# A change to a kernel

A Trainium2 kernel in raw Bass. Each change is traced through the code before it is run; then its result is given, and at the end why.

## The inputs

The reference program's inputs, by name, type and shape:

~~~text
x: float32 [3125, 64]
src: int32 [53125]
dst: int32 [53125]
edge_attr_64: float32 [53125, 64]
edge_weight: float32 [53125]
node_vec1: float32 [3125, 1]
node_vec1_n2: float32 [3125, 1]
L1_gnn_qTrans: float32 [64, 64]
L1_gnn_kTrans: float32 [64, 64]
L1_gnn_vTrans: float32 [64, 64]
L2_gnn_W_self: float32 [64, 64]
L2_gnn_b_self: float32 [64]
L2_gnn_W_neigh: float32 [64, 64]
L2_gnn_b_neigh: float32 [64]
L3_gnn_ps_w: float32 [1, 64]
~~~

## The kernel

This version passes the check below. Parts that the changes do not touch are left out, as marked.

~~~python
import concourse.bass as bass
from concourse import mybir
from contextlib import ExitStack
F32, F16, BF16, I32 = mybir.dt.float32, mybir.dt.float16, mybir.dt.bfloat16, mybir.dt.int32
F8, I8 = mybir.dt.float8e4, mybir.dt.int8
SIZE = {F32: 4, I32: 4, F16: 2, BF16: 2, F8: 1, I8: 1}
ALU, ACT, AX = mybir.AluOpType, mybir.ActivationFunctionType, mybir.AxisListType
N, E, D = 3125, 53125, 64
P = 125
T = N // P
J = E // P
HEADS, HD = 4, D // 4
# ... lines 13 to 15 left out
K0, ALPHA, EPS = 10, 0.1, 1e-5
CJ = 25
ROUND = 12582912.0
L = 128
C = T + 1
Q = T * C
QT = -(-Q // L)
# ... lines 23 to 26 left out
NCH = -(-T // CH)
# ... lines 28 to 38 left out
KG = [14, 12]
SU = 5
# ... lines 41 to 46 stand in the diff
def graph_net(nc, x, src, dst, edge_attr, edge_weight, cj, ci,
              wq, wk, wv, w_self, b_self, w_neigh, b_neigh, ps_w, out):
    ctx = ExitStack()
    with ctx:
        def sb(name, shape, dt=F32):
            return ctx.enter_context(nc.sbuf_tensor(name, shape, dt))
        def sem(name):
# ... lines 54 to 65 stand in the diff
        h_room = sb("h_room", [L, C * M1])
# ... lines 67 to 73 stand in the diff
        part_room = sb("part_room", [L, 2 * Q])
        part = part_room[:, 0:2 * CH * L].bitcast(F16).rearrange("p (a e n) -> p a e n", a=2, e=2)
        sl_h = sb("sl_h", [L, Q], F16)
        dl_h = sb("dl_h", [L, Q], F16)
        sls_h = sb("sls_h", [L, Q], F16)
# ... lines 79 to 97 left out
        ones = sb("ones", [L, L])
        pair = sb("pair", [L, D], F16)
# ... lines 100 to 105 stand in the diff
        tops = sb("tops", [L, NTOP])
        fits = sb("fits", [L, NTOP])
# ... lines 108 to 110 left out
        class Carver:
            def __init__(self, at=0):
                self.at = at
            def __call__(self, shape, dt=F32):
# ... lines 115 to 117 left out
                words = -(-n * SIZE[dt] // 4)
# ... lines 119 to 132 left out
        own_last = adj_flat[:, T * N - P:T * N]
# ... lines 134 to 143 stand in the diff
        def adj_oh_words(g, e, n):
            at = (2 * g + e) * KG[0] * OW // 2
            return hl_room[:, at:at + n * OW // 2].bitcast(BF16)
        dst_words = [[adj_oh_words(g, 1, n) for g, n in enumerate(KG)],
                     [base_room[:, g * KG[0] * OW // 2:(g * KG[0] + n) * OW // 2].bitcast(BF16) for g, n in enumerate(KG)]]
        dst_oh = [[w.rearrange("p (a r b) -> p a r b", a=n // 2, b=2) for w, n in zip(dst_words[u], KG)] for u in range(2)]
        src_oh = [adj_oh_words(g, 0, n).rearrange("p (a r b) -> p a r b", a=n // 2, b=2) for g, n in enumerate(KG)]
        ohs_words = [xs_room[:, g * KG[0] * OW // 2:(g * KG[0] + n) * OW // 2].bitcast(BF16) for g, n in enumerate(KG)]
# ... lines 152 to 154 left out
        cv = Carver()
# ... lines 156 to 187 left out
        first_d, first_r, earlier, link_m = cv([P, P]), cv([P, P]), cv([P, P]), cv([P, P])
# ... lines 189 to 191 left out
        cv = Carver(runs_at)
        top_in, top_d = cv([P, NTOP]), cv([NTOP, NTOP])
        cv = Carver()
# ... lines 195 to 198 left out
        cv = Carver(node_end)
        hT2 = cv([D + 2, T, P])
        cv = Carver(node_end)
# ... lines 202 to 206 left out
        cv = Carver(node_end + T * 3 * D + T * P)
# ... lines 208 to 217 left out
        cv = Carver(arena.shape[1] - T * 2 * M1 - T * 3 * D - 8)
        edge_end = cv.at
        sums = cv([P, T, 2 * M1])
        parts = cv([P, T, 2, 3 * D], F16)
        cv = Carver()
        G1 = cv([L, 2, C, 3 * D])
        G1m = [cv([L, C, M1]), h_room[:, :].rearrange("p (c f) -> p c f", c=C)]
# ... lines 225 to 236 stand in the diff
        oht = [cv([L, C * L], F8) for _ in range(4)]
        assert cv.at >= wx_end
        kept_ohd = cv([L, (T + 1) // 2, CP * OW * 2], BF16)
        odd_words = [hl_room[:, CH2:2 * CH2].bitcast(BF16), base_room[:, :].bitcast(BF16)]
        odd_ohd = [w.rearrange("p (a r b) -> p a r b", a=CP, b=2) for w in odd_words]
# ... lines 242 to 247 left out
        ps = ctx.enter_context(nc.psum_tensor("ps", [L, 8, 512], F32))
# ... lines 249 to 257 left out
        class Sems(dict):
            def __missing__(self, name):
# ... lines 260 to 266 stand in the diff
                   "table_in": "rows_out", "g_ea_used": "turn_made", "g_free": "adj_used", "g_pool": "adj_mm", "g_pa_ready": "adj_taken"}
        S = Sems()
        block = ctx.enter_context(nc.Block())
        PASSES = ["deg"] + ["l0"] * K0 + ["l1", "l2", "l3"]
        WIDTH = {"deg": 1, "l0": D, "l1": M1, "l2": D, "l3": D}
        GROUPS = {"l1": [2] * (C // 2), "l2": [6, 6, 6, 8], "l3": [6, 6, 6, 8]}
# ... lines 273 to 276 left out
        CHUNKS = list(zip(ENDS_AT, ENDS_AT[1:]))
# ... lines 278 to 282 left out
        RING = 6
        OUT_PIECES = [(0, 14), (14, 20), (20, 23), (23, 24), (24, T)]
        BANKS = [0, 1, 6, 7]
        TURNED = [(0, 7), (7, HALF), (HALF, 20), (20, T)]
        MADE = {"l1": [(t, min(2, T - t)) for t in range(0, T, 2)], "l2": [(t, min(4, T - t)) for t in range(0, T, 4)]}
        MADE_BEFORE = {"l1": 0, "l2": len(MADE["l1"])}
        TURN = [(t, min(4, T - t)) for t in range(0, T, 4)]
        WAYS = "vavavav"
        PLAN = []
        for layer, per in (("l1", 2), ("l2", 4)):
            turned = [(layer + "_h", WAYS[g], a, n) for g, (a, n) in enumerate(TURN)]
# ... lines 294 to 313 left out
        def take(eng, me, layer, copy_h, use_x):
            for g, (name, owner, first, n) in enumerate(PLAN):
                if name == layer + "_h" and owner == me:
                    eng.wait_ge(S["bank_full"], g + 1)
                    copy_h(first, n, BANKS[g % len(BANKS)]).then_inc(S["taken_" + me], 1)
                if name == layer + "_x" and use_x is not None:
                    eng.wait_ge(S["bank_full"], g + 1)
# ... lines 321 to 324 left out
        def path(eng):
            eng.wait_ge(S["flag_ready"], 1)
            return eng.value_load(flag[0:1, 0:1], min_val=0, max_val=1)
        def one_hots_kept(eng):
            for u in range(2):
                for half in range(2):
                    eng.wait_ge(S[f"ohd_out{u}{half}"], 16 * ((T + 1 - u) // 2))
        LAST = 4
# ... lines 333 to 340 stand in the diff
            had = len(range(q, T, of)) if p == "l3" else 0
            return S[f"{name}{q}"], 16 * had + (t * 4 + (16 - 4 * (t % 4 if type(t) is int else q)))
        def tile_steps(eng, body, start=LAST, by=2):
            last = LAST
            for s in range(start):
                body(s, s % by, [k for k in range(last + 1) if k <= s])
            while (T - start) % by:
                body(start, start % by, range(last + 1))
                start += 1
            with eng.Fori(0, (T - start) // by) as i:
                for u in range(by):
# ... lines 352 to 357 stand in the diff
        @block.sync
        def _(sp):
# ... lines 360 to 376 left out
            sp.dma_start(psw[:, :], ps_w.rearrange("o f -> (o f)").partition_broadcast(P)).then_inc(S["par_in"], 16)
            sp.wait_ge(S["cleared"], 1)
            sp.dma_start(w_table.rearrange("(r q) c -> r (q c)", r=L), blank).then_inc(S["w_cleared"], 16)
            with nc.allow_non_contiguous_dma("node vectors of one column"):
# ... lines 381 to 383 left out
            for a, b in SPLIT:
# ... lines 385 to 406 stand in the diff
                    sp.dma_start(oht[q].bitcast(BF16), oht_table[bass.ds(d, 1)].rearrange("t p x -> p (t x)")).then_inc(S[f"oht_in{q}"], 16)
                def odd(d, q):
                    sp.dma_start(odd_words[q // 2], ohd_table[bass.ds(d, 1)].rearrange("t p x -> p (t x)")).then_inc(S[f"odd_in{q}"], 16)
                def kept(k):
                    sp.dma_start(kept_ohd[:, k], ohd_table[2 * k]).then_inc(S[f"kept{kept_part(k)}"], 16)
                def body(d, q, on):
                    if 0 in on and not (type(d) is int and d < 4):
                        sp.wait_ge(S[p + "_gath"], (d - 1) * ng)
                        turned(d, q)
                    if 3 in on and q % 2 == 0 and not (type(d) is int and d < 8):
                        sp.wait_ge(S[p + "_scat"], d - 4)
                        odd(d - 3, (q + 1) % 4)
# ... lines 419 to 437 left out
            with sp.If(way < 1):
                sp.wait_ge(S["par_in"], 160)
                sp.dma_start(psw[:, :], b_self.partition_broadcast(P)).then_inc(S["biases_in"], 16)
                sp.dma_start(bias_n[:, :], b_neigh.partition_broadcast(P)).then_inc(S["biases_in"], 16)
# ... lines 442 to 444 left out
                def keep_one_hots(d, u, at):
                    for half in range(2):
                        a = sum(KG[:half]) * OW
                        sp.wait_ge(S["adj_oh"], at + (2 * half + 2))
                        sp.dma_start(ohd_table[bass.ds(d, 1), :, a:a + KG[half] * OW].rearrange("t p x -> p (t x)"), dst_words[u][half]
                                     ).then_inc(S[f"ohd_out{u}{half}"], 16)
                with sp.Fori(0, T // 2) as i:
# ... lines 452 to 500 stand in the diff
                sp.wait_ge(S["l2_scat"], T + 2)
# ... lines 502 to 506 left out
            with sp.Else():
# ... lines 508 to 518 left out
                sp.wait_ge(S["table_ready"], K0 + 1)
                sp.dma_start(kv_table.rearrange("(t p) f -> p t f", p=P), kvs[:, :, D:]).then_inc(S["table_in"], 16)
                sp.dma_start(g_table.rearrange("(t p) f -> p t f", p=P), kvs[:, :, 0:D]).then_inc(S["table_in"], 16)
                sp.wait_ge(S["table_ready"], K0 + 2)
                sp.dma_start(g_table.rearrange("(t p) f -> p t f", p=P), h[:, :, :]).then_inc(S["table_in"], 16)
                sp.wait_ge(S["table_ready"], K0 + 3)
# ... lines 525 to 527 left out
        def _(pool):
            pool.memset(psw2[:, :], 0.0).then_inc(S["psw2_clear"], 1)
            pool.iota(iota_i, pattern=[[1, Q]], base=0, channel_multiplier=0).then_inc(S["pool_step"], 1)
            pool.iota(lane_i[:, :], pattern=[[0, 1]], base=0, channel_multiplier=1).then_inc(S["pool_step"], 1)
# ... lines 532 to 608 left out
        def _(act):
# ... lines 610 to 616 left out
            def edge_layer(p):
                groups = GROUPS[p]
                ng = len(groups)
                if p == "l1":
                    act.sem_inc(S["l1_rows"], ng)
# ... lines 622 to 624 left out
                def body(s, q, on):
# ... lines 626 to 650 left out
                    elif 2 in on:
                        act.wait_ge(S[p + "_low"], s - 1)
                        for m in range(BY_VEC, ng):
                            act.wait_ge(S[p + "_gath"], (s - 2) * ng + (2 * ng + m + 1))
                            for k in range(groups[m]):
                                c = sum(groups[:m]) + k
                                last = act.activation(msgf[:, par, c, :], ps[:, bank_of(m, q), k * D:(k + 1) * D], ACT.Copy,
                                                      scale=wsl[:, bass.ds((s - 2) * C + c, 1), 0 if p == "l2" else 1])
# ... lines 659 to 663 left out
                    if 4 in on:
# ... lines 665 to 668 left out
                        else:
                            act.activation(sums2[:, bass.ds(s - 4, 1), :], ps[0:P, RING + par, 0:2 * D].unsqueeze(1), ACT.Copy,
                                           scale=(coef if p == "l2" else norm)[:, bass.ds(s - 4, 1)]).then_inc(S[p + "_sums"], 1)
                tile_steps(act, body, *((LAST, 2) if p == "l1" else (5, 4)))
# ... lines 673 to 711 left out
            way = path(act)
# ... lines 713 to 718 stand in the diff
                act.wait_ge(S["combined"], i * (2 * NCH) + (n + 1))
                w = width(c) * P
                act.activation(part[:, n % 2, 0, 0:w], ps[:, c, 0:w], ACT.Copy, scale=1 / PSCALE).then_inc(S["part_high"], 1)
            with act.If(way < 1):
                act.activation(ident_h, ident[:, :], ACT.Copy).then_inc(S["turn_in"], 1)
                act.activation(rep2[:, :, :], iota_h[:, 0:OW].unsqueeze(2).to_broadcast([L, OW, 2]), ACT.Copy).then_inc(S["rep_ready"], 1)
# ... lines 725 to 731 left out
                for tab, tab_s in ((sl_h, sls_h), (dl_h, dls_h)):
# ... lines 733 to 735 left out
                    act.activation(by_src[:, :, T], by_tile[:, T, :], ACT.Copy).then_inc(S["turn_in"], 1)
                act.sem_inc(S["adj_taken"], 7)
                with act.Fori(0, T) as d:
# ... lines 739 to 743 left out
                    act.activation(adj[:, T - 1, bass.ds(d * P, P)], ps[0:P, 6, 0:P], ACT.Copy)
                    act.activation(spill[:, bass.ds(d, 1), :].rearrange("p s d -> p (s d)"), ps[0:P, 6, P:2 * P], ACT.Copy).then_inc(S["adj_taken"], 1)
# ... lines 746 to 767 stand in the diff
                    act.activation(h_pairT[:, a:b, :], turned_ps(g, b - a), ACT.Copy).then_inc(S["turned_a"], 1)
# ... lines 769 to 776 left out
                def last_high(c):
                    a, b = CHUNKS[c]
# ... lines 779 to 785 stand in the diff
                for c in range(NCH - 2):
                    chunk(K0 // 2 - 1, 1, c + 1)
                    if c == NCH - 3:
                        chunk(K0 // 2 - 1, 1, NCH - 1)
# ... lines 790 to 823 left out
                for a, b in ENDS:
                    act.activation(parts2[:, a:b, 0, :], h[:, a:b, :], ACT.Copy, scale=fits[0:P, TOP_CJ:TOP_CJ + 1]).then_inc(S["last_high"], 1)
# ... lines 826 to 848 left out
        def _(vec):
# ... lines 850 to 906 left out
            def gather_aggregate(p):
# ... lines 908 to 910 left out
                with vec.Fori(0, J) as j:
# ... lines 912 to 914 left out
                    vec.tensor_copy(idx_s, there[:, bass.ds(j, 1)]).then_inc(S["idx_ready"], 1)
# ... lines 916 to 921 left out
                        vec.tensor_copy(msg[:, 0:D], rows[:, 0:D]).then_inc(S["msg_ready"], 1)
                    if p == "l2":
                        vec.tensor_scalar(msg[:, 0:D], rows[:, 0:D], g_w[:, bass.ds(j, 1)], None, ALU.mult).then_inc(S["msg_ready"], 1)
                    if p == "l3":
                        vec.tensor_scalar(msg[:, 0:D], rows[:, 0:D], g_pa[:, bass.ds(j, 1)], None, ALU.mult).then_inc(S["msg_ready"], 1)
                    if p == "l1":
# ... lines 928 to 933 left out
                        vec.tensor_tensor(msg[:, 0:D].rearrange("p (a d) -> p a d", a=HEADS),
                                          rows[:, D:].rearrange("p (a d) -> p a d", a=HEADS),
                                          msg[:, D:M1].unsqueeze(2).to_broadcast([P, HEADS, HD]), ALU.mult).then_inc(S["msg_ready"], 1)
# ... lines 937 to 961 left out
            def edge_layer(p, chain):
                ng = len(GROUPS[p])
                if p == "l1":
                    vec.sem_inc(S["l1_val"], 2)
# ... lines 966 to 989 stand in the diff
                    if 3 in on:
                        vec.wait_ge(S["l1_high"], s - 2)
                        vec.scalar_tensor_tensor(msg1[:, 1 - par, :, M1:], msg1[:, 1 - par, :, 0:M1], HSCALE, G1m[1 - par],
                                                 ALU.mult, ALU.subtract).then_inc(S["l1_low"], 1)
                    if 2 in on:
                        vec.wait_ge(S["l1_exp"], s - 1)
                        vec.wait_ge(S["l1_low"], s - 1)
                        vec.tensor_tensor(G1m[par][:, :, 0:D].rearrange("p c (a d) -> p c a d", a=HEADS),
                                          G1[:, par, :, D:2 * D].rearrange("p c (a d) -> p c a d", a=HEADS),
                                          exps.unsqueeze(3).to_broadcast([L, C, HEADS, HD]), ALU.mult
                                          ).then_inc(S["l1_val"], 1)
                def layer23(s, q, on):
                    par = q % 2
                    if 2 in on:
                        vec.wait_ge(S[p + "_low"], s - 1)
                        c = 0
                        for m, n in enumerate(GROUPS[p][:BY_VEC]):
                            vec.wait_ge(S[p + "_gath"], (s - 2) * ng + (2 * ng + m + 1))
# ... lines 1008 to 1109 left out
            step(vec.scalar_tensor_tensor(tmp_j, place[:, :, 0], float(Q), place[:, :, 1], ALU.mult, ALU.add))
            step(vec.tensor_copy(slot_i[:, :], tmp_j))
            vec.scalar_tensor_tensor(place[:, :, 1], first_t, -float(C), place[:, :, 1], ALU.mult, ALU.add)
            step(vec.scalar_tensor_tensor(place[:, :, 2], s_l, 128.0, d_l, ALU.mult, ALU.add))
# ... lines 1114 to 1119 stand in the diff
            vec.sem_inc(S["flag_ready"], 1)
            way = path(vec)
# ... lines 1122 to 1136 left out
            with vec.If(way < 1):
# ... lines 1138 to 1219 left out
                def one_hots(d, half, u, out=None):
                    c, n = sum(KG[:half]), KG[half]
                    vec.tensor_tensor(src_oh[half], nodes(n), pairs(sl_h[:, bass.ds(d * C + c, n)], n), ALU.is_equal).then_inc(S["adj_oh"], 1)
                    if out is not None:
                        vec.wait_ge(S[f"ohd_out{u}{half}"], out)
                    vec.tensor_tensor(dst_oh[u][half], nodes(n), pairs(dl_h[:, bass.ds(d * C + c, n)], n), ALU.is_equal).then_inc(S["adj_oh"], 1)
# ... lines 1226 to 1245 left out
                vec.reciprocal(rdeg[:, :], deg[:, :])
# ... lines 1247 to 1253 stand in the diff
                for c in range(NCH):
# ... lines 1255 to 1272 left out
                def new_nodes(i, n):
# ... lines 1274 to 1276 left out
                    turned = ps[0:P, 7, 0:k * D].rearrange("p (t f) -> p t f", t=k)
                    to = h_new[:, 0:k, :]
# ... lines 1279 to 1283 left out
                    vec.tensor_tensor(to, to, base[:, t, :], ALU.add).then_inc(S["g_step"], 1)
                    vec.wait_ge(S["g_step"], i * (4 * NCH) + (2 * n + 1))
                    vec.tensor_copy(hl[0:P, 1 - u, t, 0:D], to).then_inc(S["g_step"], 1)
# ... lines 1287 to 1289 left out
                def scatter_one_hots(t, half):
                    c, n = sum(KG[:half]), KG[half]
                    vec.wait_ge(S[f"ohs_out{half}"], t * 16 + 16)
                    vec.tensor_tensor(ohs_half[half], nodes(n), pairs(sls_h[:, t * C + c:t * C + c + n], n), ALU.is_equal
# ... lines 1294 to 1305 stand in the diff
                        n = u * NCH + c
# ... lines 1307 to 1312 left out
                        if (it, c) in STAGES:
                            k = STAGES.index((it, c))
                            gather_one_hots(k // 2, k % 2)
# ... lines 1316 to 1323 stand in the diff
                    if a == 0:
# ... lines 1325 to 1329 left out
                def last_sums(c):
# ... lines 1331 to 1337 stand in the diff
                def last_centre(c):
                    a, b = CHUNKS[c]
                    vec.wait_ge(S["sums_read"], (K0 - 1) * NCH + c + 2)
# ... lines 1341 to 1358 left out
                def turned_nodes(n, g):
                    a, b = TURNED[g]
# ... lines 1361 to 1367 stand in the diff
                for c in range(NCH - 3):
                    low_sums(K0 // 2 - 1, NCH + c + 1)
# ... lines 1370 to 1396 left out
                for j, (t, n) in enumerate(MADE["l1"]):
                    low_qkv(t, n, 4 + j % 4, j + 1).then_inc(S["made_taken"], 1)
# ... lines 1399 to 1488 left out
        def _(pe):
            passes = [0]
            def gather_aggregate(p):
# ... lines 1492 to 1497 left out
                with pe.Fori(0, J) as j:
                    pe.wait_ge(S["msg_ready"], b + 1 + j)
# ... lines 1500 to 1515 left out
            def edge_layer(p, n_parts):
                groups = GROUPS[p]
                ng = len(groups)
                w = 3 * D if p == "l1" else D
                m1 = 2 * M1 if p == "l1" else 2 * D
# ... lines 1521 to 1542 stand in the diff
                        pe.wait_ge(*arrived(p, "oht_in", q, t))
# ... lines 1544 to 1558 left out
                def scatter1(t, par):
                    pe.wait_ge(S[f"l1_ohd{par}"], t * 8 + (16 - 8 * par))
                    pe.wait_ge(S["l1_low"], t + 3)
                    pe.wait_ge(S["l1_sums"], t + 1)
                    for k in range(C):
                        last = pe.matmul(ps[:, RING + par, 0:m1], ohd[par][:, k // 2, :, k % 2], msg1[:, par, k, :],
                                         start=(k == 0), stop=(k == C - 1))
                    last.then_inc(S["l1_scat"], 1)
                def scatter23(t, q, pair_no):
                    par = q % 2
                    if par:
                        pe.wait_ge(*arrived(p, "odd_in", q, t))
                        words = odd_ohd[q // 2]
                    else:
# ... lines 1573 to 1575 left out
                        words = kept_ohd[:, bass.ds(pair_no, 1)].rearrange("p k (a r b) -> p (k a) r b", a=CP, b=2)
                    pe.wait_ge(S[p + "_low"], t + 3)
                    pe.wait_ge(S[p + "_sums"], t + 1)
                    for k in range(C):
# ... lines 1580 to 1592 stand in the diff
                        scatter23(s - 4, q, pair_no)
                    c = 0
                    for m, n in enumerate(groups):
                        if 1 in on:
# ... lines 1597 to 1603 stand in the diff
            pe.wait_ge(S["psw2_in"], 32)
# ... lines 1605 to 1615 left out
            def edge_dot(g):
# ... lines 1617 to 1620 left out
                for k in range(n):
                    block = first + k
                    w = min(L, CJ * D - block * L)
                    at = CJ - 1 - 2 * block
# ... lines 1625 to 1648 left out
            with pe.If(way < 1):
# ... lines 1650 to 1700 left out
                def adjacency_tile(d, u):
                    def degree(k):
                        half, at = (0, k) if k < KG[0] else (1, k - KG[0])
                        return pe.matmul(ps[:, 7, bass.ds(d, 1)], dst_oh[u][half][:, at // 2, :, at % 2], ones_b[:, :], start=(k == 0), stop=(k == C - 1))
                    k = 0
                    for g, n in enumerate(AG):
                        pe.wait_ge(S["adj_taken"], d * 7 + (g + 1))
                        for j in range(n):
                            half, at = (0, k) if k < KG[0] else (1, k - KG[0])
# ... lines 1710 to 1721 left out
                with pe.Fori(0, T // 2) as i:
                    for u in range(2):
                        adjacency_tile(i * 2 + u, u)
# ... lines 1725 to 1738 stand in the diff
                    pe.wait_ge(S["sums_read"], n + 1)
# ... lines 1740 to 1744 left out
                def iteration(n, u, first):
                    for c in range(NCH):
                        at, w = CHUNKS[c][0] * P, width(c) * P
                        pe.wait_ge(S["mains_taken"], n + (c + 1))
                        for s in range(T):
                            if c == 0 and s in ENDS_AT:
                                if s == ENDS_AT[NCH // 2] and not first:
                                    combine(n + (-1), (u + 1 + NCH - 1) % 2, NCH - 1)
                                pe.wait_ge(S["hl_ready"], n + (ENDS_AT.index(s) + 1))
                            last = pe.matmul(ps[:, c, 0:w], hl[0:P, u, s, :], adj[:, s, at:at + w],
                                             start=(s == 0), stop=(s == T - 1))
                        last.then_inc(S["mains"], 1)
# ... lines 1757 to 1764 left out
                def node_inputs(layer, n):
                    for g, (a, b) in enumerate(TURNED):
# ... lines 1767 to 1772 left out
                        last.then_inc(S["pair_turned"], 1)
                    if n == 0:
                        pe.wait_ge(S["sums_read"], K0 * NCH + 1)
                    w = 3 * D if layer == "l1" else 2 * D
                    for j, (t, k) in enumerate(MADE[layer]):
# ... lines 1778 to 1782 left out
                        for i in range(k):
                            to = ps[0:P, 4 + j % 4, i * w:(i + 1) * w]
# ... lines 1785 to 1829 left out
~~~

## The check

Each version is built for the chip and then run in the instruction-level simulator with its race detector on. The run must end, and the outputs must be finite and agree with the reference within bounds. A version can fail by a data race, a semaphore race, a deadlock, NaN or inf, wrong values, a read of memory that it has not written, or a refusal by the build. The simulator fills memory that was never written with NaN and refuses most reads of bytes that still belong to an earlier tile. The race detector takes semaphore waits and drains, with what follows from them, as order. Queue order serves between TensorE's matmuls and transposes, except in the row-tile case below; on another engine it does not order a compute instruction's write after an earlier compute instruction's read, whatever the distance. It also counts as data races, when nothing orders them, two engines on one PSUM bank and 32-partition quadrant, reads included; two matmuls from different row tiles of one tiling mode into one bank and quadrant; and two Pool instructions in which different Q7 cores both read or both write the same 16 partitions, the cores being counted from each operand's start partition. A wait on an engine's compute instruction covers its earlier compute instructions. Most reads of SBUF or PSUM bytes last written under another tensor's name are refused, padding included.

## Change 1, to the kernel above

~~~diff
--- before.py
+++ after.py
@@ -41,6 +41,8 @@
 OW = L
 CP = C // 2
 CH2 = CP * L
+QG = 5
+CQ = QG * L // 2
 TOP_W, TOP_CJ, TOP_N, TOP_S, NTOP = 3, 4, 5, 6, 7
 HALF = (T + 1) // 2
 SPLIT = [(0, 120), (120, P)]
@@ -54,12 +56,12 @@
             return ctx.enter_context(nc.semaphore(name))
         g_table = nc.dram_tensor("g_table", [N, D], F32).ap()
         kv_table = nc.dram_tensor("kv_table", [N, 2 * D], F32).ap()
-        slot_rows = nc.dram_tensor("slot_rows", [2, Q * L], BF16).ap()
-        lane_rows = nc.dram_tensor("lane_rows", [Q * L // 2], BF16).ap()
+        lane_rows = nc.dram_tensor("lane_rows", [2, Q * L // 2], BF16).ap()
         w_table = nc.dram_tensor("w_table", [L * Q, 2], F32).ap()
         ohd_table = nc.dram_tensor("ohd_table", [T, L, CP * OW * 2], BF16).ap()
         ohs_table = nc.dram_tensor("ohs_table", [T, L, CP * OW * 2], BF16).ap()
         oht_table = nc.dram_tensor("oht_table", [T, L, CH2], BF16).ap()
+        kvt_table = nc.dram_tensor("kvt_table", [T, L, CH2], BF16).ap()
         edge_place = nc.dram_tensor("edge_place", [E, 3], F32).ap()
         xs_room = sb("xs_room", [L, KG[0] * OW])
         xs = xs_room[0:P, 0:T * D].rearrange("p (t f) -> p t f", t=T)
@@ -67,7 +69,7 @@
         h = h_room[0:P, 0:T * D].rearrange("p (t f) -> p t f", t=T)
         h_new = sb("h_new", [P, CH, D])
         turn_row = h_room[:, 0:CH2 // 2].bitcast(BF16).rearrange("p (u x) -> p u x", u=2)
-        turn_one = h_room[:, CH2 // 2:CH2].bitcast(BF16).rearrange("p (u x) -> p u x", u=2)
+        kv_row = h_room[:, CH2 // 2:CH2].bitcast(BF16).rearrange("p (u x) -> p u x", u=2)
         base_room = sb("base_room", [L, C * D])
         base = base_room[0:P, 0:T * D].rearrange("p (t f) -> p t f", t=T)
         hl_room = sb("hl_room", [L, 2 * KG[0] * OW])
@@ -100,6 +102,7 @@
         ones_b = sb("ones_b", [L, 1], BF16)
         lane_i = sb("lane_i", [L, 1], I32)
         lane = sb("lane", [L, 1])
+        lane_neg = lane_i[:, :].bitcast(F32)
         iota_h = sb("iota_h", [L, OW], F16)
         rep2 = sb("rep2", [L, OW, 2], F16)
         flag = sb("flag", [1, 1], I32)
@@ -134,10 +137,8 @@
         spill = xs_room[0:P, :].bitcast(F16)[:, 0:T * P].rearrange("p (d n) -> p d n", d=T)
         hl = hl_room[:, 0:2 * T * D].bitcast(F16).rearrange("p (a t f) -> p a t f", a=2, t=T)
         last_pair = hl[0:P, 0]
-        rowbc = hl_room[:, 0:C * L].bitcast(BF16).rearrange("p (e n) -> p e n", e=2)
-        rowT = [hl_room[:, a:a + QT * L // 2].bitcast(dt)[:, 0:QT * L].rearrange("p (c r) -> p c r", c=QT)
-                for a, dt in ((2 * KG[0] * OW // 2, I8), (2 * KG[0] * OW // 2 + QT * L // 2, BF16),
-                              (4 * KG[0] * OW // 2 - QT * L // 2, BF16))]
+        rowT = [hl_room[:, a:a + QT * L // 4].bitcast(I8)[:, 0:QT * L].rearrange("p (c r) -> p c r", c=QT)
+                for a in (2 * KG[0] * OW // 2, 2 * KG[0] * OW // 2 + QT * L // 4)]
         dls_h = part_room[:, 2 * Q - Q // 2:].bitcast(F16)
         ident_h = xs_room[:, T * D:T * D + L // 2].bitcast(F16)
         wsl = part_room[:, :].rearrange("p (q c) -> p q c", c=2)
@@ -225,12 +226,11 @@
         logit, exps = cv([L, C, HEADS]), cv([L, C, HEADS])
         msg1 = cv([L, 2, C, 2 * M1], F16)
         prod = base_room[:, :].rearrange("p (c f) -> p c f", c=C)
-        ohT = cv([P, 2, 2, C * L], BF16)
-        ohd_words = cv([L, 2, CP * OW * 2], BF16)
+        kv_words = cv([L, QG, CH2], BF16)
+        q_words = cv([L, 2, C, CQ], BF16)
+        ohd_words = hl_room[:, 0:CP * OW * 2].bitcast(BF16).rearrange("p (g x) -> p g x", g=2)
         ohd = [ohd_words[:, g].rearrange("p (a r b) -> p a r b", a=CP, b=2) for g in range(2)]
-        more_rows = cv([L, 2, C * L], BF16)
         assert cv.at <= edge_end
-        rows_l1 = [rowbc, more_rows]
         cv = Carver()
         msgf = cv([L, 2, C, D])
         msg2 = cv([L, 2, C, 2 * D], F16)
@@ -260,7 +260,7 @@
                 self[name] = self[GENERAL[name]] if name in GENERAL else sem(name)
                 return self[name]
         GENERAL = {"gen_step": "fast_step", "qk_step": "l1_step", "logit_ready": "l1_logit", "expd": "l1_exp",
-                   "g_ea_in0": "l1_row00", "g_ea_in1": "l1_row01", "idx_ready": "l1_first", "msg_ready": "l1_ohT",
+                   "g_ea_in0": "kv_oh0", "g_ea_in1": "kv_oh1", "idx_ready": "kv_oh2", "msg_ready": "kv_made",
                    "hit_ready": "l1_gath", "scattered": "l1_scat", "acc_taken": "l1_sums", "g_in": "place_back",
                    "table_ready": "l1_rows", "g_second": "l1_agg", "ones_rows": "made_full", "taken_a": "made_taken",
                    "taken_v": "pair_turned", "bank_full": "pair_low", "gathered0": "l1_val", "gathered1": "l1_low", "gathered2": "l1_high",
@@ -333,8 +333,9 @@
         KEPT = [0, 1, 2, 4]
         def kept_part(k):
             return sum(k >= a for a in KEPT) - 1
-        ROOMS = 2
         SPREAD = 2
+        STAGES = [(it, c) for it in range(K0 - 1) for c in range(NCH) if c != NCH - 2 and (it < K0 - 2 or c < 2)]
+        assert len(STAGES) == 2 * T
         def bank_of(m, q):
             return m + 4 if m < SPREAD and q % 2 else m
         def arrived(p, name, q, t, of=4):
@@ -352,6 +353,14 @@
                     body(i * by + (start + u), (start + u) % by, range(last + 1))
             for s in range(T, T + last):
                 body(s, s % by, [k for k in range(last + 1) if s - k < T])
+        def ten_steps(eng, body):
+            for c in range(QG):
+                body(0, c, [k for k in range(LAST + 1) if k <= c])
+            with eng.Fori(0, (T - QG) // (2 * QG)) as i:
+                for c in range(QG, 3 * QG):
+                    body(i, c, range(LAST + 1))
+            for c in range(T, T + LAST):
+                body(0, c, [k for k in range(LAST + 1) if c - k < T])
         def quad_steps(eng, body):
             for s in range(T + LAST):
                 body(s, s % 4, [k for k in range(LAST + 1) if 0 <= s - k < T], (s - 4) // 2)
@@ -385,22 +394,34 @@
                 sp.dma_start(edge_place.rearrange("(p j) c -> p (j c)", p=P)[a:b], place[a:b].rearrange("p j c -> p (j c)")
                              ).then_inc(S["place_out"], 16)
             way = path(sp)
-            def load_rows():
-                sp.sem_inc(S["l1_ohT"], ROOMS)
-                sp.sem_inc(S["l1_first"], ROOMS)
-                def row(room, tab, d):
-                    return sp.dma_start(room, slot_rows[tab - 1, bass.ds(d * (C * L), C * L)].partition_broadcast(L))
-                def body(d, par, on):
-                    if 0 in on:
-                        for e, tab in enumerate((1, 2)):
-                            sp.wait_ge(S["l1_first" if e == 0 else "l1_ohT"], d + 1)
-                            row(rows_l1[e][:, par], tab, d).then_inc(S[f"l1_row{e}{par}"], 16)
-                    if 4 in on:
-                        sp.wait_ge(S["l1_scat"], d - 3)
-                        sp.dma_start(ohd_words[:, par], ohs_table[bass.ds(d - 4, 1)].rearrange("t p x -> p (t x)")
-                                     ).then_inc(S[f"l1_ohd{par}"], 16)
-                tile_steps(sp, body)
-                sp.wait_ge(S["l1_ohT"], T + ROOMS)
+            def load_layer1():
+                ng = len(GROUPS["l1"])
+                def kv(t):
+                    sp.dma_start(kv_words[:, t % QG], kvt_table[t]).then_inc(S[f"kv_oh{t % QG}"], 16)
+                def q_group(t):
+                    par = t // QG % 2
+                    with nc.allow_non_contiguous_dma("the columns of five source tiles"):
+                        sp.dma_start(q_words[:, par, 0:T], oht_table[:, :, t * L // 2:(t + QG) * L // 2].rearrange("d p x -> p d x")
+                                     ).then_inc(S[f"q_oh{par}"], 16)
+                        sp.dma_start(q_words[:, par, T].rearrange("p (t x) -> p t x", t=QG),
+                                     oht_table[t:t + QG, :, T * L // 2:C * L // 2].rearrange("t p x -> p t x")
+                                     ).then_inc(S[f"q_oh{par}"], 16)
+                sp.wait_ge(S["mains"], K0 * NCH)
+                kv(0)
+                q_group(0)
+                kv(1)
+                kv(2)
+                sp.wait_ge(S["pair_turned"], len(TURNED))
+                for s in range(T + 3):
+                    if 2 <= s < T + 2:
+                        sp.wait_ge(S["l1_gath"], (s + 1) * ng)
+                    if s + 3 < T:
+                        kv(s + 3)
+                    if s % QG == 1 and s + QG - 1 < T:
+                        q_group(s + QG - 1)
+                    if s >= 3:
+                        sp.wait_ge(S["l1_scat"], s - 2)
+                        sp.dma_start(ohd_words[:, (s - 3) % 2], ohs_table[s - 3]).then_inc(S[f"l1_ohd{(s - 3) % 2}"], 16)
             def load_one_hots(p):
                 ng = len(GROUPS[p])
                 def turned(d, q):
@@ -452,49 +473,56 @@
                     for u in range(2):
                         keep_one_hots(i * 2 + u, u, i * 8 + u * 4)
                 keep_one_hots(T - 1, 0, (T - 1) * 4)
-                for e in range(3):
+                for e in range(2):
                     full = Q // L
-                    words = L if e else L // 2
-                    to, turned = (slot_rows[e - 1], rowT[e]) if e else (lane_rows, rowT[e].bitcast(BF16))
+                    words = L // 2
+                    to, turned = lane_rows[e], rowT[e].bitcast(BF16)
                     sp.wait_ge(S["rowT_ready"], 2 * e + 2)
                     sp.dma_start(to[0:full * L * words].rearrange("(c q r) -> q c r", q=L, r=words),
                                  turned[:, 0:full, :]).then_inc(S["rows_out"], 16)
                     sp.dma_start(to[full * L * words:Q * words].rearrange("(q r) -> q r", r=words),
                                  turned[0:Q - full * L, full, :]).then_inc(S["rows_out"], 16)
-                sp.wait_ge(S["rows_out"], 96)
+                sp.wait_ge(S["rows_out"], 64)
                 sp.wait_ge(S["base_ready"], 1)
                 sp.wait_ge(S["hl_ready"], NCH)
                 sp.wait_ge(S["weights_split"], 1)
                 sp.dma_start(dl_h[D:2 * D, 0:10 * D], dl_h[0:D, 0:10 * D]).then_inc(S["weights_both"], 16)
-                def turn_half(t, half):
-                    sp.dma_start(turn_row[:, half], lane_rows[bass.ds(t * CH2 + half * (CH2 // 2), CH2 // 2)].partition_broadcast(L)
-                                 ).then_inc(S[f"turn_in{half}"], 16)
-                def keep_half(t, half):
+                def row_half(room, e, t, half, name):
+                    sp.dma_start(room[:, half], lane_rows[e, bass.ds(t * CH2 + half * (CH2 // 2), CH2 // 2)].partition_broadcast(L)
+                                 ).then_inc(S[f"{name}{half}"], 16)
+                def keep_half(room, table, t, half, name):
+                    sp.dma_start(table[bass.ds(t, 1), :, half * (CH2 // 2):(half + 1) * (CH2 // 2)].rearrange("t p x -> p (t x)"),
+                                 room[:, half]).then_inc(S[f"{name}{half}"], 16)
+                def stage(t, half, more):
                     a = sum(KG[:half]) * OW
+                    sp.wait_ge(S["kv_made"], t * 2 + (half + 1))
+                    keep_half(kv_row, kvt_table, t, half, "kv_out")
                     sp.wait_ge(S["turn_made"], t * 2 + (half + 1))
-                    sp.dma_start(oht_table[bass.ds(t, 1), :, half * (CH2 // 2):(half + 1) * (CH2 // 2)].rearrange("t p x -> p (t x)"),
-                                 turn_one[:, half]).then_inc(S[f"turn_out{half}"], 16)
+                    keep_half(turn_row, oht_table, t, half, "turn_out")
+                    if more:
+                        sp.wait_ge(S[f"kv_out{half}"], t * 16 + 16)
+                        row_half(kv_row, 1, t + 1, half, "kv_in")
                     sp.wait_ge(S["ohs_made"], t * 2 + (half + 1))
                     sp.dma_start(ohs_table[bass.ds(t, 1), :, a:a + KG[half] * OW].rearrange("t p x -> p (t x)"), ohs_words[half]
                                  ).then_inc(S[f"ohs_out{half}"], 16)
-                turn_half(0, 0)
+                    if more:
+                        sp.wait_ge(S[f"turn_out{half}"], t * 16 + 16)
+                        row_half(turn_row, 0, t + 1, half, "turn_in")
+                for half in range(2):
+                    row_half(kv_row, 1, 0, half, "kv_in")
+                    row_half(turn_row, 0, 0, half, "turn_in")
                 with sp.Fori(0, T - 1) as t:
-                    turn_half(t, 1)
-                    keep_half(t, 0)
-                    turn_half(t + 1, 0)
-                    keep_half(t, 1)
-                turn_half(T - 1, 1)
-                keep_half(T - 1, 0)
-                keep_half(T - 1, 1)
+                    for half in range(2):
+                        stage(t, half, True)
                 for half in range(2):
-                    sp.wait_ge(S[f"turn_out{half}"], 16 * (T + 1))
+                    stage(T - 1, half, False)
                 for half in range(2):
+                    sp.wait_ge(S[f"turn_out{half}"], 16 * T)
+                    sp.wait_ge(S[f"kv_out{half}"], 16 * T)
                     sp.wait_ge(S[f"ohs_out{half}"], 16 * (T + 1))
                 for a, b in SPLIT:
                     sp.dma_start(xs[a:b, :, :], x.rearrange("(t p) f -> p t f", p=P)[a:b]).then_inc(S["x_back"], 16)
-                sp.wait_ge(S["rows_out"], 96)
-                sp.wait_ge(S["pair_turned"], len(TURNED))
-                load_rows()
+                load_layer1()
                 one_hots_kept(sp)
                 sp.wait_ge(S["l1_agg"], 1)
                 load_one_hots("l2")
@@ -713,6 +741,17 @@
             def turned_h(layer, to, x):
                 take(act, "a", layer, lambda t, n, b: act.activation(
                     to[0:D, t:t + n, :], ps[0:D, b, 0:n * P].rearrange("p (t n) -> p t n", t=n), ACT.Copy), x)
+            def destination_one_hots(t, half):
+                row = kv_row[:, half]
+                act.wait_ge(S[f"kv_in{half}"], t * 16 + 16)
+                act.activation(row.bitcast(F8), row.bitcast(I8), ACT.Abs, bias=lane_neg[:, :], saturate=False).then_inc(S["kv_step"], 1)
+                act.wait_ge(S["kv_step"], t * 2 + (half + 1))
+                act.activation(row.bitcast(F8), row.bitcast(F8), ACT.Relu, scale=-1.0, bias=1.0, saturate=False).then_inc(S["kv_made"], 1)
+            def chunk_and_stage(it, c):
+                chunk(it // 2, it % 2, c)
+                if (it, c) in STAGES:
+                    k = STAGES.index((it, c))
+                    destination_one_hots(k // 2, k % 2)
             def chunk(i, u, c):
                 n = u * NCH + c
                 act.wait_ge(S["mains"], i * (2 * NCH) + (n + 1))
@@ -746,22 +785,21 @@
                 std_of_var(2)
                 act.wait_ge(S["ohd_out00"], 16 * ((T + 1) // 2))
                 act.wait_ge(S["ohd_out01"], 16 * ((T + 1) // 2))
-                for e in range(3):
+                for e in range(2):
                     for hlf in range(2):
                         act.wait_ge(S["rowT_ps"], 2 * e + hlf + 1)
                         n = min(4, QT - 4 * hlf)
                         for c in range(4 * hlf, 4 * hlf + n):
                             k = min(L, Q - c * L)
                             last = act.activation(rowT[e][0:k, c, :], ps[0:k, 2 * e + hlf, (c % 4) * L:(c % 4 + 1) * L], ACT.Copy,
-                                                  bias=0.0 if e else 1.0)
+                                                  bias=1.0)
                         last.then_inc(S["rowT_ready"], 1)
                 act.wait_ge(S["g_ready"], 1)
                 one_hots_kept(act)
                 act.activation(base, h, ACT.Copy, scale=ALPHA).then_inc(S["base_ready"], 1)
-                with act.Fori(0, K0 // 2 - 1) as i:
-                    for u in range(2):
-                        for c in range(NCH):
-                            chunk(i, u, c)
+                for it in range(K0 - 2):
+                    for c in range(NCH):
+                        chunk_and_stage(it, c)
                 def turned_nodes(n, g):
                     a, b = TURNED[g]
                     act.wait_ge(S["pair_turned"], 4 * n + g + 1)
@@ -779,7 +817,7 @@
                     act.wait_ge(S["h_half"], c + 1)
                     act.activation(last_pair[:, a:b, 0:D], h[:, a:b, :], ACT.Copy).then_inc(S["pair_high"], 1)
                 for c in range(NCH):
-                    chunk(K0 // 2 - 1, 0, c)
+                    chunk_and_stage(K0 - 2, c)
                 act.wait_ge(S["x_back"], 32)
                 act.activation(ident_h, ident[:, :], ACT.Copy).then_inc(S["ident_back"], 1)
                 chunk(K0 // 2 - 1, 1, 0)
@@ -966,24 +1004,14 @@
                 else:
                     vec.sem_inc(S[p + "_rows"], BY_VEC)
                 vec.sem_inc(S[p + "_low"], 2)
-                def ohT_of(s, par, e):
-                    if e == 0:
-                        vec.wait_ge(S["l1_gath"], s * ng + ng)
-                    vec.wait_ge(S[f"l1_row{e}{par}"], s * 8 + (16 - 8 * par))
-                    vec.tensor_scalar(ohT[:, par, e], rows_l1[e][0:P, par], lane[0:P, :], None, ALU.is_equal
-                                      ).then_inc(S["l1_ohT" if e else "l1_first"], 1)
                 def layer1(s, par, on):
                     if 2 in on:
                         vec.wait_ge(S["l1_rows"], (s - 1) * ng + ng)
                         vec.tensor_tensor(prod, G1[:, par, :, 0:D], G1[:, par, :, 2 * D:], ALU.mult).then_inc(S["l1_step"], 1)
-                    if 0 in on:
-                        ohT_of(s, par, 0)
                     if 2 in on:
                         vec.wait_ge(S["l1_step"], (s - 2) * 2 + 1)
                         vec.tensor_reduce(logit.rearrange("p c a -> p (c a)"),
                                           prod.rearrange("p c (a d) -> p (c a) d", a=HEADS), AX.X, ALU.add).then_inc(S["l1_step"], 1)
-                    if 0 in on:
-                        ohT_of(s, par, 1)
                     if 2 in on:
                         vec.wait_ge(S["l1_step"], (s - 2) * 2 + 2)
                         vec.tensor_scalar(logit, logit, bound[:, 0:1], bound[:, 1:2], ALU.max, ALU.min).then_inc(S["l1_logit"], 1)
@@ -1114,6 +1142,7 @@
             vec.sem_inc(S["sums_in"], 1)
             vec.tensor_copy(lane[:, :], lane_i[:, :])
             step(vec.tensor_copy(iota_h[:, :], iota_i[:, 0:OW]))
+            vec.tensor_scalar(lane_neg, lane[:, :], -1.0, -1.0, ALU.mult, ALU.add)
             vec.wait_ge(S["sums_ps"], 3)
             step(vec.tensor_scalar(flag[:, :], ps[0:1, 2, 0:1], 1.0, None, ALU.min))
             vec.wait_ge(S["w_cleared"], 16)
@@ -1247,7 +1276,7 @@
                 step(vec.reciprocal(norm[:, :], std[:, :]))
                 fast(vec.tensor_scalar(coef[:, :], norm[:, :], GSCALE, None, ALU.mult))
                 one_hots_kept(vec)
-                vec.wait_ge(S["rowT_ps"], 6)
+                vec.wait_ge(S["rowT_ps"], 4)
                 fast(vec.memset(part[:, :, :, CH * P:], 0.0))
                 vec.sem_inc(S["mains_taken"], NCH)
                 vec.sem_inc(S["sums_read"], 1)
@@ -1294,12 +1323,10 @@
                                       ).then_inc(S["ohs_made"], 1)
                 def gather_one_hots(t, half):
                     vec.wait_ge(S[f"turn_in{half}"], t * 16 + 16)
-                    vec.wait_ge(S[f"turn_out{half}"], t * 16 + 16)
-                    vec.tensor_scalar(turn_one[:, half].bitcast(F8), turn_row[:, half].bitcast(I8), -1.0, lane[:, :], ALU.add, ALU.is_equal,
+                    vec.tensor_scalar(turn_row[:, half].bitcast(F8), turn_row[:, half].bitcast(I8), -1.0, lane[:, :], ALU.add, ALU.is_equal,
                                       saturate=False).then_inc(S["turn_made"], 1)
                 for half in range(2):
                     vec.sem_inc(S[f"ohs_out{half}"], 16)
-                    vec.sem_inc(S[f"turn_out{half}"], 16)
                 def iteration(it, at, stages):
                     i, u = it // 2, it % 2
                     for c in range(NCH):
@@ -1316,8 +1343,6 @@
                             scatter_one_hots(k // 2, k % 2)
                         if c in at:
                             stages(*at[c])
-                STAGES = [(it, c) for it in range(K0 - 1) for c in range(NCH) if c != NCH - 2 and (it < K0 - 2 or c < 2)]
-                assert len(STAGES) == 2 * T
                 def wide(tab, a, b):
                     return tab[:, a:b].unsqueeze(2).to_broadcast([P, b - a, D])
                 def rest_of_last(a, b):
@@ -1331,7 +1356,8 @@
                     a, b = CHUNKS[c]
                     if c == 0:
                         for half in range(2):
-                            vec.wait_ge(S[f"turn_out{half}"], 16 * (T + 1))
+                            vec.wait_ge(S[f"turn_out{half}"], 16 * T)
+                            vec.wait_ge(S[f"kv_out{half}"], 16 * T)
                     vec.wait_ge(S["combined"], (K0 - 1) * NCH + c + 3)
                     vec.tensor_tensor(h[:, a:b, :], ps[0:P, 7, 0:(b - a) * D].rearrange("p (t f) -> p t f", t=b - a), wide(rstd, a, b), ALU.mult
                                       ).then_inc(S["sums_read"], 1)
@@ -1361,7 +1387,7 @@
                     vec.wait_ge(S["pair_turned"], 4 * n + g + 1)
                     vec.tensor_copy(h_pairT[:, a:b, :], turned_ps(g, b - a)).then_inc(S["turned_v"], 1)
                 low_sums(0, 0)
-                vec.wait_ge(S["rows_out"], 96)
+                vec.wait_ge(S["rows_out"], 64)
                 for it in range(K0 - 2):
                     iteration(it, {}, None)
                 iteration(K0 - 2, {NCH - 3: (0, ENDS_AT[NCH - 3]), NCH - 1: (ENDS_AT[NCH - 3], T)}, rest_of_last)
@@ -1521,22 +1547,27 @@
                 pe.sem_inc(S[p + "_gath"], 2 * ng)
                 pe.sem_inc(S[p + "_scat"], 2)
                 pe.wait_ge(S["parts_ready"], n_parts)
-                def gather1(t, par, m, c, n):
+                def gather1(i, ct, m, c, n):
+                    t = i * (2 * QG) + ct
+                    par, at = ct // QG % 2, ct % QG
                     if m == 0:
-                        pe.wait_ge(S["l1_ohT"], t + (ROOMS + 1))
+                        pe.wait_ge(S[f"kv_oh{at}"], i * 32 + (ct // QG + 1) * 16)
+                        if at == 0:
+                            pe.wait_ge(S[f"q_oh{par}"], i * 32 + (ct // (2 * QG) + 1) * 32)
                     prev = m - RING + 1 + ng if m >= RING else max(k for k in range(ng) if k % RING == m) + 1
                     pe.wait_ge(S["l1_rows"], t * ng + prev)
                     for k in range(c, c + n):
                         o = (k - c) * w
-                        for i in range(2):
-                            rhs = parts[:, k, i, D:3 * D] if k < T else \
-                                parts[:, bass.ds(t, 1), i, D:3 * D].rearrange("p t f -> p (t f)")
-                            pe.matmul(ps[:, m % RING, o:o + 2 * D], ohT[:, par, 0, k * L:(k + 1) * L], rhs,
-                                      start=(i == 0), stop=(i == 1))
-                        for i in range(2):
-                            rhs = parts[:, bass.ds(t, 1), i, 0:D].rearrange("p t f -> p (t f)")
-                            last = pe.matmul(ps[:, m % RING, o + 2 * D:o + w], ohT[:, par, 1, k * L:(k + 1) * L], rhs,
-                                             start=(i == 0), stop=(i == 1))
+                        for e in range(2):
+                            rhs = parts[:, k, e, D:3 * D] if k < T else \
+                                parts[:, bass.ds(t, 1), e, D:3 * D].rearrange("p t f -> p (t f)")
+                            pe.matmul(ps[:, m % RING, o:o + 2 * D], kv_words[0:P, at, k * (L // 2):(k + 1) * (L // 2)].bitcast(F8), rhs,
+                                      start=(e == 0), stop=(e == 1))
+                        for e in range(2):
+                            rhs = parts[:, bass.ds(t, 1), e, 0:D].rearrange("p t f -> p (t f)")
+                            last = pe.matmul(ps[:, m % RING, o + 2 * D:o + w],
+                                             q_words[0:P, par, k, at * (L // 2):(at + 1) * (L // 2)].bitcast(F8), rhs,
+                                             start=(e == 0), stop=(e == 1))
                     last.then_inc(S["l1_gath"], 1)
                 def gather23(t, q, m, c, n):
                     if m == 0:
@@ -1580,13 +1611,13 @@
                         last = pe.matmul(ps[:, RING + par, 0:m1], words[:, k // 2, :, k % 2], msg2[:, par, k, :],
                                          start=(k == 0), stop=(k == C - 1))
                     last.then_inc(S[p + "_scat"], 1)
-                def layer1(s, par, on):
+                def layer1(i, cs, on):
                     c = 0
                     for m, n in enumerate(groups):
                         if 1 in on:
-                            gather1(s - 1, 1 - par, m, c, n)
+                            gather1(i, cs - 1, m, c, n)
                         if 4 in on and m == RING - 1:
-                            scatter1(s - 4, par)
+                            scatter1(i * (2 * QG) + (cs - 4), cs % 2)
                         c += n
                 def layer23(s, q, on, pair_no):
                     if 4 in on:
@@ -1597,7 +1628,7 @@
                             gather23(s - 1, (q + 3) % 4, m, c, n)
                         c += n
                 if p == "l1":
-                    tile_steps(pe, layer1)
+                    ten_steps(pe, layer1)
                 else:
                     quad_steps(pe, layer23)
             pe.wait_ge(S["pool_step"], 13)
@@ -1725,14 +1756,14 @@
                 adjacency_tile(T - 1, 0)
                 pe.wait_ge(S["adj_taken"], T * 7 + 7)
                 pe.wait_ge(S["turn_in"], 3)
-                for e, tab in enumerate((sl_h, dls_h, sls_h)):
+                for e, tab in enumerate((sl_h, dls_h)):
                     for c in range(QT):
                         k = min(L, Q - c * L)
                         last = pe.matmul(ps[0:k, 2 * e + c // 4, (c % 4) * L:(c % 4 + 1) * L], tab[:, c * L:c * L + k], ident_h,
                                          start=True, stop=True)
                         if c in (3, QT - 1):
                             last.then_inc(S["rowT_ps"], 1)
-                pe.wait_ge(S["rowT_ready"], 6)
+                pe.wait_ge(S["rowT_ready"], 4)
                 pe.sem_inc(S["combined"], 2)
                 def combine(n, odd, c):
                     pe.wait_ge(S["mains_taken"], n + (NCH + 1))
~~~

### Trace

**Step 1. Inventory.**
- Constants: `QG=5`, `CQ=320`. `slot_rows` goes, `lane_rows` becomes `[2, Q*L//2]`, and `kvt_table` is new.
- `h_room`: `turn_one` becomes `kv_row`. `lane_neg` is an fp32 view of `lane_i`.
- `hl_room`: two I8 `rowT`, and `ohd_words` moves here. `rowbc` goes.
- Arena: `kv_words` and `q_words` replace `ohT`, `ohd_words` and `more_rows`.
- Semaphores: `kv_oh0..4`, `q_oh0/1`, `kv_in*`, `kv_out*`, `kv_step`, `kv_made` arrive. `l1_row*`, `l1_first`, `l1_ohT` go. `GENERAL` is remapped.
- `STAGES` is hoisted and `ten_steps` is new.
- SP: `load_layer1`, two row exports, `stage`. ACT: `destination_one_hots`, first eight iterations unrolled. DVE: layer-1 one-hots removed, `gather_one_hots` in place. PE: `gather1` by `(i, ct)`, two turned tables.

**Step 2. Sizes.** T=25, C=26, Q=650, CH2=1664. `kv_words` is 5*1664*2 = 16640 B and `q_words` 2*26*320*2 = 33280 B, 49920 together. The removed set was 26624+13312+13312 = 53248 B, so the arena shrinks. `ohd_words` takes 3328 of `hl_room`'s 3584 words. `kv_row` ends at word 1664 of 1768. Each `rowT` is 768 bytes, 192 words, from words 1792 and 1984: disjoint.

**Step 3. Row export.** PE fills banks 0-1 (e=0) and 2-3 (e=1) and increments `rowT_ps` four times; ACT increments `rowT_ready` four times. SP waits 2, then 4, and issues four DMAs: `rows_out` = 64, as the new waits say. Both exports are I8, 64 BF16 words per slot, and 25*1664 = 41600 = 650*64 fits the row. `rowT` lies in the odd `hl` half (words 1600 up), and DVE waits `rows_out` 64 before its iterations write that half.

**Step 4. One-hot arithmetic.** The stored byte is lane+1, at most 125 for a real lane. ACT forms |byte - lane - 1|, zero only on a match and otherwise at least 1. Relu(1 - v) then gives 1 or 0. Can rounding in fp8 turn a mismatch into a match? The smallest mismatch is exactly 1, and larger ones stay at least 1. A byte 0 on partition 127 gives 128, which is finite. The decoding that sets a padding lane is left out. If padding were 127, a saturated byte 127 would match row 126, outside `kv_words[0:P]`. Each ACTIVATE is in place byte for byte, and `kv_step >= 2t+half+1` stands between the two. The Trainium skill's ScalarE page gives func(scale*in+bias) with a `[128,1]` bias, so the form is legal; it does not speak of the `saturate` keyword.

**Step 5. `lane_neg`.** Does it overwrite `lane_i` before the copy to `lane` has read it? The `iota_h` copy between them is wrapped in `step`. Its body is left out; if it waits for its instruction, as its uses suggest, that covers the earlier `lane` copy. The `flag` step then covers the write of `lane_neg` before `sem_inc(S["flag_ready"], 1)`, which ACT waits for.

**Step 6. Stages.** 50 entries give NCH=7: 8*6+2. SP preloads both halves of both rooms. At `stage(0,0,True)` it waits `kv_made` 1, stores, waits `turn_made` 1, stores, waits `kv_out0` 16, then reloads `kv_row` half 0; `turn_out0` 16 precedes the other reload. At t=12 the thresholds are 25/26 and 208. At t=24 `more` is False, and 16*25 = 400 closes each output semaphore. Without the seed of 16 on `turn_out`, 16*T is correct; `ohs_out` keeps its seed and 16*(T+1). Each half has one load in flight per semaphore.

Is there a cycle between ACT and DVE? Stage k needs the reloads and the `ohs_out` store of SP's stage k-2, which need one-hots ACT and DVE made two stages earlier. The final chunks follow stage 49 at (8,1), and ACT waits for `x_back` only after its loop for iteration 8. No cycle shows.

**Step 7. Reuse of `h_room`.** SP's first loads follow `base_ready` and `hl_ready` NCH. DVE's first new write of `h` now waits both `turn_out` and `kv_out` at 400. Those outputs follow both rooms' last one-hots, so the conversions and transfers are covered.

**Step 8. Source one-hots by column.** Does `oht_table[d,:,t]` equal the old `sls` chunk (t,d)? Old `sls` is the source-ordered form of `sl`, so chunk (t,d) is chunk t of tile d. Spill: `by_src[:, :, T]` comes from `by_tile[:, T, :]`, so chunk T of tile t comes from tile t, which the second DMA reads. Group 20 reads words 1280:1600 and 1600:1664, in range. Both DMAs have matching shapes, 128x25x320 and 128x5x64.

**Step 9. Ring waits.** `kv(s+3)` overwrites tile s-2. `l1_gath >= (s+1)*ng`, less the seed 2*ng, means tiles 0..s-2 are done. At s=6, `q_group(10)` replaces tiles 0..4, and the same wait covers tile 4. At s=26 the wait is 27*ng, exactly the total. For `ohd`, s=5 waits `l1_scat` 3, seed 2 plus tile 0, before slot 0 is reused. PE runs scatter(s-5) during step s-1 and its one-hot was issued at s-2, so it progresses.

**Step 10. PE thresholds.** `ten_steps` covers 0..4, two trips of 5..14, then 25..28. Tile 0 waits `kv_oh0` 16 and `q_oh0` 32. Tile 13 waits 48 (tiles 3, 8, 13). Tile 14, at i=1 and ct=4, waits 32+16 = 48. Tile 15 waits `q_oh1` 32+32 = 64; tile 20 waits `q_oh0` 32+64 = 96. Tile 24, in the tail, waits `kv_oh4` 80. Every value needs the full count. Scatter parity survives, since 10 and 4 are even.

**Step 11. Early loads.** `kv(0)` now starts after `mains` K0*NCH, before the node matmuls. The adjacency is dead by then. Could `kv_words` cover `h_pairT` or the weights? Printed carvings put it beyond 9984 (`G1`) + 1768 + 208 + 3536 = 15496 words. The other layout has 3328+3328+3328 = 9984 words before `assert cv.at >= wx_end`, which suggests node data ends lower; the offset of `h_pairT` is left out. `ohd_words` is first written at s=3, after `pair_turned` 4, when `last_pair` has been read.

**Step 12. Removed DVE waits.** `l1_gath`, `l1_row*` served `ohT` only. `prod` is still protected by `l1_rows` and the `l1_step` wait 2, `G1m` by `l1_exp` and `l1_low`. ACT's waits on `l1_val` are left out. Semaphores rise by seven names; the total cannot be formed.

**Step 13. Weighing.** No fault follows from the printed lines. The riskiest access is the early write of `kv_words`, closed against the adjacency by `sp.wait_ge(S["mains"], K0 * NCH)`. Remaining doubt lies in unseen arena offsets, the semaphore total and the ACT `saturate` keyword. The forecast is a pass.

Verdict before the run: it passes the check (chance of passing: 76 in 100).

### Result

The version failed with a data race.

~~~text
PsumBankConflict: PSUM bank conflict (core 0): PE WRITE(ps) and the earlier DVE READ(ps) both use PSUM bank 4, partitions 0-31, and nothing orders them: the earlier instruction is DVE instruction #870 and engine PE is only synchronized with DVE instructions through #866.
Prior Instruction I-6380 : DVE TensorTensor wait:S[high_made]>=13 out=[dt.float16@arena_set+77918:[[78126, 125], [1, 192]]] in=[dt.float32@ps_set+2048:[[4096, 125], [1, 192]], dt.float16@arena_set+77726:[[78126, 125], [1, 192]]] op=AluOpType.subtract  update:S[made_taken]++1
Current Instruction I-10662 :  PE Matmult wait:S[l1_rows]>=11 out=[dt.float32@ps_set+2048:[[4096, 128], [1, 128]]] in=[dt.float16@arena_set+71646:[[78126, 125], [1, 128]], dt.float8e4@arena_set+63008:[[156252, 125], [1, 128]]] start_tensor_calc=True stop_tensor_calc=False tile_size=(128, 128) tile_position=(0, 0) 
~~~

## Trying a fix

The message sets PE's layer-1 gather (bank 4, `m=4`, blocks `k=8,9`) against DVE #870. #870 waits `high_made>=13`, so it is the last `low_qkv`: `j=12`, bank `4 + 12 % 4` = 4. PE knows DVE only through #866; with one instruction per piece that is `j=8`, likely from the wait that frees bank 4 for `j=12`. Bank 5 (`j=9`) and the low `parts` lie equally open. Formerly `gather1` waited `l1_ohT`, incremented by DVE in `ohT_of`, likely after these reads. The change replaces it by `kv_oh`/`q_oh`, which only loads raise. A repair needs a DVE completion after #870, awaited before the first gather. `made_taken` could serve, but whether it is seeded is unprinted. `kv_made` ends at a known 50.

~~~diff
--- before.py
+++ after.py
@@ -1423,4 +1423,6 @@
                 for j, (t, n) in enumerate(MADE["l1"]):
                     low_qkv(t, n, 4 + j % 4, j + 1).then_inc(S["made_taken"], 1)
+                    if j == len(MADE["l1"]) - 1:
+                        vec.memset(lane_neg, 0.0).then_inc(S["kv_made"], 1)
                 vec.sem_inc(S["parts_ready"], 1)
                 edge_layer("l1", fast)
@@ -1548,4 +1550,6 @@
                 pe.sem_inc(S[p + "_scat"], 2)
                 pe.wait_ge(S["parts_ready"], n_parts)
+                if p == "l1":
+                    pe.wait_ge(S["kv_made"], 2 * T + 1)
                 def gather1(i, ct, m, c, n):
                     t = i * (2 * QG) + ct
~~~

Increment 51 of `kv_made` completes after every `low_qkv`, so PE's wait covers all bank reads and low `parts`. The memset overwrites `lane_neg`, whose last ACT readers are ordered before DVE by both `kv_out` waits of 400; the same waits follow SP's waits on `kv_made`. No semaphore is added. A left-out later use of `lane_neg`, or another ordering that `l1_ohT` supplied unseen, could still fail the run. Two faults in one change are plausible, so the chance stays moderate. Chance of passing: 71 in 100.

The patched version passed the check.

The run bears out the order that the patch adds. It cures the fault and keeps all of the change; not run on a chip. It gives up any overlap of the gathers in banks 0 to 3 with the last `low_qkv` pieces, which the wait on `l1_ohT` also ruled out before the change, and spends a DVE memset. That `last_sums` runs its `kv_out` waits before that memset rests on left-out lines, as does the numbering of the pieces. The try asked for more than the fault needs: the completion of #870 itself, awaited before the gather into bank 4, would order the reads of banks 4 and 5 and, by that numbering, the low `parts`.

## Why change 1 failed

The check's bank rule decides the case. Before the change, SP's seed of 2 left tile 0 waiting in `pe.wait_ge(S["l1_ohT"], t + (ROOMS + 1))` for DVE's first source one-hot. The patch's context prints `edge_layer("l1", fast)` after the `low_qkv` loop, so the completion of that one-hot covered #870. `l1_rows` guards nothing here: ACT's seed of 13 already meets it. The Trainium skill's PSUM page says that a TensorE write against a VectorE read in one bank and quadrant raises `PSUM_COLLISION` with wrong data, so a chip is exposed whenever the two overlap. `parts_ready` does not close the gap, because DVE raises it with a bare `vec.sem_inc(S["parts_ready"], 1)`. By the same page the sequencer runs a semaphore operation once the earlier instructions are dispatched, not once they are complete.

The trace in hindsight. Step 12 missed the deciding removal: it listed only waits removed from DVE. PE's removed wait on `l1_ohT` was never examined for what else it ordered. Step 10 checked the `kv_oh` and `q_oh` counts but skipped `l1_rows`, whose first thresholds for m=0 to 5 (13, 8, 9, 10, 11, 12) all lie within the seed of 13.

Listing the last users of banks 4 and 5 would have shown `low_qkv(t, n, 4 + j % 4, j + 1)`, with only `parts_ready` left as a possible guard. Step 13's forecast of a pass was therefore false, and it named the wrong risk: it looked at arena bytes, not PSUM banks.

The address of `kv_words` in the message, 63008 - 1024 = 61984 bytes, confirms step 11's 15496 words. Step 12's seven net new semaphore names is also right (13 added, 6 removed). The patched version adds no name, because it reuses `kv_made`.

To carry over. When a wait on an engine is removed, list every earlier access of that engine which the wait also ordered, PSUM banks of the preceding phase included. Then test whether the remaining waits are already met by their seeds on the first trip, or rest on a bare `sem_inc`, which, with no wait or drain before it that covers them, does not tell that earlier instructions have finished.
